# A change to a kernel

A Trainium2 kernel in raw Bass. Each change is traced through the code before it is run; then its result is given, and at the end why.

## The inputs

From the reference program:

~~~python
kernel_name = 'mk_conv_seq_d2_conv_nchw64_r4_80fe60'
~~~

The reference program's inputs, by name, type and shape:

~~~text
x: float32 [16, 16, 64, 64]
L0_conv_filt: float32 [16, 1, 9, 9]
L1_conv_weights: float32 [2304, 1]
~~~

## The kernel

This version passes the check below.

~~~python
import concourse.bass as bass
from concourse import mybir
from contextlib import ExitStack
def blur_binary_conv(nc, x, filt, weights, out):
    f32, i32, f8 = mybir.dt.float32, mybir.dt.int32, mybir.dt.float8e4
    ALU, ACT, AX = mybir.AluOpType, mybir.ActivationFunctionType, mybir.AxisListType
    B, C, H, W = x.shape
    K1 = filt.shape[2]
    K2 = 3
    CO = out.shape[1]
    PAD1 = K1 // 2
    S = 8
    NT = H // S
    NI = NT + 1
    SR, RQ = 2, 4
    GROUPS = C // 4
    PAIRS = C // 2
    HALVES = 2
    TH = NT // HALVES
    N = TH * NT * B
    STEPS = HALVES * GROUPS
    ROWS1 = 2 * S + S - 1
    ROW0 = S - 1
    PITCH = ROWS1 * S * 2
    TABLE = S * PITCH
    SLOTS = S + 2
    RUN = N // 4
    SLOT = 2 * S * RUN
    PAIR = SLOTS * SLOT
    R2, Q2 = 4, 2
    WINDOWS = 4
    GB = 4
    KINDS = 3
    MAIN, FROM_ABOVE, FROM_BELOW = range(KINDS)
    WLEN = KINDS * WINDOWS * 128
    RING, Y_RING = 4, 3
    KL = 4
    WARM_UP = 34
    COQ = 4
    table = nc.dram_tensor("filter_table", (C * TABLE,), f32)
    sign_words = nc.dram_tensor("sign_words", (HALVES * PAIRS * PAIR,), f32)
    weight_words = nc.dram_tensor("weight_words", (C * R2 * Q2 * WLEN // 4,), f32)
    ctx = ExitStack()
    with ctx:
        def sb(name, shape, dt):
            return ctx.enter_context(nc.sbuf_tensor(name, shape, dt))
        def sem(name):
            return ctx.enter_context(nc.semaphore(name))
        filt_pad = sb("filt_pad", [C, K1, 3 * S], f32)
        table_sb = sb("table_sb", [C, S, K1, S, 2], f32)
        w_in = sb("w_in", [C, CO, K2, K2], f32)
        w_out = sb("w_out", [128, C * K2 * K2], f32)
        w_abs = sb("w_abs", [128, C * K2 * K2], f32)
        w_sum = sb("w_sum", [128, 1], f32)
        scale = sb("scale", [128, 1], f32)
        w_rows = sb("w_rows", [C, R2, Q2, KINDS, WINDOWS, 128], f8)
        w_band = sb("w_band", [128, KINDS, WINDOWS, 128], f8)
        zeros = sb("zeros", [HALVES * PAIRS, SLOT], f32)
        x_raw = sb("x_raw", [128, GROUPS, NI, RQ, W], f32)
        x_edge = sb("x_edge", [128, GROUPS, 2, NI, RQ, S], f32)
        x_t = sb("x_t", [128, GROUPS, NI, NI, 32], f32)
        bands = sb("bands", [128, 2 * GROUPS, 2, 64, 2], f32)
        idle_sign = sb("idle_sign", [C, 1], f32)
        idle = sb("idle", [128, N], mybir.dt.bfloat16)
        ones_raw = sb("ones_raw", [128, 2, RQ, S], f32)
        ones_cols = sb("ones_cols", [128, 2, 32], f32)
        ones_t = sb("ones_t", [128, NI, NI], f32)
        flip_cols = sb("flip_cols", [128, NT * NT], i32)
        flip = sb("flip", [128, HALVES, TH * NT, B // 4], i32)
        sg = sb("sg", [128, HALVES, PAIRS, N], f8)
        taps = sb("taps", [128, HALVES, GB, 4, N], f8)
        y_cols = sb("y_cols", [128, Y_RING, N], f32)
        y_sb = sb("y_sb", [128, HALVES, CO // COQ, 2, S, W], f32)
        ps_a = [[ctx.enter_context(nc.psum_tensor(f"ps_a{a}{i}", [128, N], f32)) for i in range(2)]
                for a in range(2)]
        ps_b = [ctx.enter_context(nc.psum_tensor(f"ps_b{i}", [128, N], f32)) for i in range(RING)]
        filt_pad_zeroed, filt_loaded, w_loaded = sem("filt_pad_zeroed"), sem("filt_loaded"), sem("w_loaded")
        table_zeroed, table_filled, table_stored = sem("table_zeroed"), sem("table_filled"), sem("table_stored")
        pads_zeroed, edges_zeroed, edges_ready = sem("pads_zeroed"), sem("edges_zeroed"), sem("edges_ready")
        x_pool_loaded = sem("x_pool_loaded")
        x_loaded = [sem(f"x_loaded{G}") for G in range(GROUPS)]
        bands_loaded = [sem(f"bands_loaded{G}") for G in range(GROUPS)]
        tiles_ready = sem("tiles_ready")
        ones_set, ones_cut, ones_turned, ones_filled, ones_ready = (
            sem("ones_set"), sem("ones_cut"), sem("ones_turned"), sem("ones_filled"), sem("ones_ready"))
        idle_zeroed, sign_table_loaded = sem("idle_zeroed"), sem("sign_table_loaded")
        norm_done, flip_cols_ready, flip_ready = sem("norm_done"), sem("flip_cols_ready"), sem("flip_ready")
        abs_ready, sum_ready, scale_ready = sem("abs_ready"), sem("sum_ready"), sem("scale_ready")
        w_rows_zeroed, w_signs_placed, w_rows_ready = (
            sem("w_rows_zeroed"), sem("w_signs_placed"), sem("w_rows_ready"))
        w_rows_stored, w_band_loaded = sem("w_rows_stored"), sem("w_band_loaded")
        zeros_ready, slots_zeroed = sem("zeros_ready"), sem("slots_zeroed")
        sums_done, signs_taken, signs_ready = sem("sums_done"), sem("signs_taken"), sem("signs_ready")
        signs_stored = [sem(f"signs_stored{s}") for s in range(STEPS)]
        taps_pool_loaded = [sem(f"taps_pool_loaded{h}") for h in range(HALVES)]
        taps_loaded = [sem(f"taps_loaded{h}") for h in range(HALVES)]
        y_summed, y_scaled, y_turned = sem("y_summed"), sem("y_scaled"), sem("y_turned")
        sp_stored, act_stored, pool_stored = sem("sp_stored"), sem("act_stored"), sem("pool_stored")
        block = ctx.enter_context(nc.Block())
        def group(h, g):
            return [(h, g, j) for j in range(2)]
        SEAM = group(0, 0) + group(0, 1) + group(0, 2)
        LATE = group(0, 3) + [b for g in range(GB) for b in group(1, g)]
        BANKS = SEAM + LATE
        ORDER = [(0, 0), (1, 0), (0, 1), (0, 2), (1, 1), (0, 3), (1, 2), (1, 3)]
        def step(h, G):
            return ORDER.index((h, G))
        def load_x(eng, G, a, sr, u, done=None):
            p = 64 * a + 32 * sr
            first = 1 if sr == 0 else 0
            eng.dma_start(x_raw[p + u:p + 32:2, G, first:first + NT].rearrange("i t r w -> i t (r w)"),
                          bass.AP(x.tensor, ((4 * G + 2 * a + u) * H + RQ * (1 - sr)) * W,
                                  [[C * H * W, B], [S * W, NT], [1, RQ * W]])
                          ).then_inc(x_loaded[G] if done is None else done, 16)
        def filter_columns(odd, d):
            return (table_sb[:, :, :, KL * odd:KL * odd + KL, d],
                    bass.AP(filt_pad, S - 1 + S * d - 2 * (KL - 1) - odd,
                            [[K1 * 3 * S, C], [1, S], [3 * S, K1], [2, KL]]))
        def load_bands(eng, G, halves=range(2)):
            eng.wait_ge(table_zeroed, 16)
            eng.wait_ge(table_stored, 16)
            for u in range(2):
                for a in halves:
                    eng.dma_start(bands[64 * a:64 * a + 64, 2 * G + u].rearrange("k r m d -> k (r m d)"),
                                  bass.AP(table, (4 * G + 2 * a + u) * TABLE,
                                          [[2 * S, S], [PITCH, S], [1, 256]])).then_inc(bands_loaded[G], 16)
        X_PARTS = [(a, sr, u) for a in range(2) for sr in range(2) for u in range(2)]
        FIRST = 5
        def wait_x(eng, G):
            if G == 0:
                eng.wait_ge(x_pool_loaded, 16 * (8 - FIRST))
            eng.wait_ge(x_loaded[G], 16 * (8 if G else FIRST))
        def store_signs(eng, h, G, a):
            for u in range(2):
                eng.dma_start(bass.AP(sign_words, (h * PAIRS + 2 * G + a) * PAIR + SLOT + u * S * RUN,
                                      [[SLOT, S], [RUN, S], [1, RUN]]),
                              sg[64 * u:64 * u + 64, h, 2 * G + a].bitcast(f32)
                              ).then_inc(signs_stored[step(h, G)], 16)
        def load_taps(eng, h, G):
            eng.wait_ge(signs_stored[step(h, G)], 16 * 4)
            for a in range(2):
                p = 16 * (2 * G + a)
                eng.dma_start(taps[p:p + 16, h].rearrange("k g j n -> k g (j n)").bitcast(f32),
                              bass.AP(sign_words, (h * PAIRS + 2 * G + a) * PAIR,
                                      [[4 * RUN, 16], [2 * SLOT, GB], [1, 4 * RUN]])
                              ).then_inc((taps_pool_loaded if step(h, G) < STEPS - 2 else taps_loaded)[h], 16)
        STAGES = [(h, gp) for h in range(HALVES) for gp in range(2)]
        QUARTERS = [(q, tb) for q in range(COQ) for tb in range(2)]
        def store_stage(eng, h, gp, share, done):
            last = max(BANKS.index(b) for b in group(h, 2 * gp) + group(h, 2 * gp + 1))
            eng.wait_ge(y_turned, 2 * (last + 1))
            for q, tb in share:
                for tq in range(2):
                    t = TH * h + 2 * tb + tq
                    eng.dma_start(
                        bass.AP(out.tensor, (q * (CO // COQ) * H + t * S + 4 * gp) * W,
                                [[CO * H * W, B], [H * W, CO // COQ], [1, 4 * W]]),
                        y_sb[32 * q + tb:32 * q + 32:2, h, :, tq, 4 * gp:4 * gp + 4].rearrange(
                            "i c r w -> i c (r w)")).then_inc(done, 16)
        @block.sync
        def _(sp):
            sp.wait_ge(filt_pad_zeroed, 1)
            sp.dma_start(filt_pad[:, :, S - 1:S - 1 + K1], filt.rearrange("c a h w -> (c a) h w")
                         ).then_inc(filt_loaded, 16)
            for part in X_PARTS[:FIRST]:
                load_x(sp, 0, *part)
            load_bands(sp, 0, (0,))
            for part in X_PARTS[:4]:
                load_x(sp, 1, *part)
            load_bands(sp, 1, (0,))
            for part in X_PARTS[:4]:
                load_x(sp, 2, *part)
            for part in X_PARTS:
                load_x(sp, 3, *part)
            for s, (h, G) in enumerate(ORDER):
                sp.wait_ge(signs_ready, s + 1)
                store_signs(sp, h, G, 0)
            load_taps(sp, *ORDER[-1])
            for h, gp in STAGES[:-1]:
                store_stage(sp, h, gp, QUARTERS[:4], sp_stored)
            store_stage(sp, *STAGES[-1], QUARTERS[:3], sp_stored)
            sp.wait_ge(sp_stored, 16 * (3 * 8 + 6))
        @block.gpsimd
        def _(pool):
            for part in X_PARTS[FIRST:]:
                load_x(pool, 0, *part, x_pool_loaded)
            def pads(groups, n):
                nc.gpsimd.memset(x_edge[:, groups].rearrange("p g e t r q -> p (g e t r q)"), 0.0
                                 ).then_inc(edges_zeroed, 1)
                pool.wait_ge(edges_zeroed, n)
                for a in range(2):
                    p = 64 * a
                    nc.gpsimd.memset(x_raw[p:p + 32, groups, 0].rearrange("p g r w -> p g (r w)"), 0.0
                                     ).then_inc(pads_zeroed, 1)
                    nc.gpsimd.memset(x_raw[p + 32:p + 64, groups, NT].rearrange("p g r w -> p g (r w)"), 0.0
                                     ).then_inc(pads_zeroed, 1)
            def edges(G):
                wait_x(pool, G)
                pool.wait_ge(pads_zeroed, 8 if G else 4)
                nc.gpsimd.tensor_copy(x_edge[:, G, 0, :, :, PAD1:].rearrange("p t r q -> p (t r) q"),
                                      x_raw[:, G, :, :, 0:PAD1].rearrange("p t r q -> p (t r) q")
                                      ).then_inc(edges_ready, 1)
                nc.gpsimd.tensor_copy(x_edge[:, G, 1, :, :, 0:PAD1].rearrange("p t r q -> p (t r) q"),
                                      x_raw[:, G, :, :, W - PAD1:].rearrange("p t r q -> p (t r) q")
                                      ).then_inc(edges_ready, 1)
            pads(slice(0, 1), 1)
            edges(0)
            pool.dma_start(w_in[:, :, :, :].rearrange("c o y x -> c o (y x)"),
                           bass.AP(weights.tensor, 0, [[K2 * K2, C], [C * K2 * K2, CO], [1, K2 * K2]])
                           ).then_inc(w_loaded, 16)
            pool.dma_start(w_out[:, :],
                           bass.AP(weights.tensor, 0, [[C * K2 * K2, CO], [0, 128 // CO], [1, C * K2 * K2]])
                           ).then_inc(w_loaded, 16)
            pads(slice(1, GROUPS), 2)
            nc.gpsimd.memset(zeros[:, :], 0.0).then_inc(zeros_ready, 1)
            nc.gpsimd.memset(w_rows[:, :, :, :, :, :].rearrange("c r q k w m -> c (r q k w m)").bitcast(f32), 0.0
                             ).then_inc(w_rows_zeroed, 1)
            edges(1)
            load_bands(pool, 2)
            pool.wait_ge(zeros_ready, 1)
            for slot in (0, SLOTS - 1):
                pool.dma_start(bass.AP(sign_words, slot * SLOT, [[PAIR, HALVES * PAIRS], [1, SLOT]]),
                               zeros[:, :]).then_inc(slots_zeroed, 16)
            edges(2)
            load_bands(pool, 3)
            pool.wait_ge(slots_zeroed, 32)
            load_taps(pool, *ORDER[0])
            edges(3)
            load_taps(pool, *ORDER[1])
            pool.wait_ge(w_signs_placed, 16)
            for kind, to, of in ((FROM_ABOVE, 1, 3), (FROM_BELOW, 2, 0)):
                nc.gpsimd.tensor_copy(w_rows[:, to, :, kind].rearrange("c q w m -> c q (w m)"),
                                      w_rows[:, of, :, MAIN].rearrange("c q w m -> c q (w m)")
                                      ).then_inc(w_rows_ready, 1)
            pool.wait_ge(w_rows_ready, 2)
            for u in range(2):
                pool.dma_start(bass.AP(weight_words, u * Q2 * WLEN // 4,
                                       [[R2 * 2 * Q2 * WLEN // 4, PAIRS], [2 * Q2 * WLEN // 4, R2],
                                        [1, Q2 * WLEN // 4]]),
                               w_rows[u::2].rearrange("c r q k w m -> c r (q k w m)").bitcast(f32)
                               ).then_inc(w_rows_stored, 16)
            pool.wait_ge(w_rows_stored, 32)
            pool.dma_start(w_band[:, :, :, :].rearrange("p k w m -> p (k w m)").bitcast(f32),
                           bass.AP(weight_words, 0, [[WLEN // 4, 128], [1, WLEN // 4]])
                           ).then_inc(w_band_loaded, 16)
            for s in range(2, STEPS - 2):
                load_taps(pool, *ORDER[s])
            for h, gp in STAGES[:-1]:
                store_stage(pool, h, gp, QUARTERS[4:], pool_stored)
            store_stage(pool, *STAGES[-1], QUARTERS[3:6], pool_stored)
            pool.wait_ge(pool_stored, 16 * (3 * 8 + 6))
        @block.vector
        def _(dve):
            nc.vector.memset(filt_pad[:, :, :], 0.0).then_inc(filt_pad_zeroed, 1)
            nc.vector.memset(idle[:, :].bitcast(f32), 0.0).then_inc(idle_zeroed, 1)
            dve.wait_ge(filt_loaded, 16)
            for d in range(2):
                nc.vector.tensor_copy(*filter_columns(0, d)).then_inc(table_filled, 1)
            def turn(G, rows=slice(0, NI)):
                wait_x(dve, G)
                dve.wait_ge(pads_zeroed, 8 if G else 4)
                nc.vector.transpose(x_t[:, G, 1:NT, rows],
                                    x_raw[:, G, rows, :, PAD1:W - PAD1].rearrange("p t r (j q) -> p j (t r) q", q=S)
                                    ).then_inc(tiles_ready, 1)
                dve.wait_ge(edges_ready, 2 * G + 2)
                for e in range(2):
                    nc.vector.transpose(x_t[:, G, e * NT, rows],
                                        x_edge[:, G, e, rows].rearrange("p t r q -> p t (r q)")
                                        ).then_inc(tiles_ready, 1)
            def ones():
                nc.vector.memset(ones_raw[:, :, :, :], 1.0).then_inc(ones_set, 1)
                dve.wait_ge(ones_set, 1)
                nc.vector.memset(ones_raw[:, 0, :, 0:PAD1], 0.0).then_inc(ones_cut, 1)
                nc.vector.memset(ones_raw[:, 1, :, PAD1:], 0.0).then_inc(ones_cut, 1)
                dve.wait_ge(ones_cut, 2)
                nc.vector.transpose(ones_cols[:, :, :], ones_raw[:, :, :, :].rearrange("p e r q -> p e (r q)")
                                    ).then_inc(ones_turned, 1)
                nc.vector.memset(ones_t[:, :, :], 1.0).then_inc(ones_turned, 1)
                dve.wait_ge(ones_turned, 2)
                for e in range(2):
                    nc.vector.tensor_copy(ones_t[:, e * NT], ones_cols[:, e, 0:NI]).then_inc(ones_filled, 1)
                dve.wait_ge(ones_filled, 2)
                nc.vector.memset(ones_t[0:32, :, 0], 0.0).then_inc(ones_ready, 1)
                nc.vector.memset(ones_t[32:64, :, NT], 0.0).then_inc(ones_ready, 1)
            def flips():
                dve.wait_ge(norm_done, 1)
                nc.vector.tensor_scalar(flip_cols[:, :], ps_b[0][:, 0:NT * NT], 0.0, -2139062144.0,
                                        ALU.is_lt, ALU.mult).then_inc(flip_cols_ready, 1)
                dve.wait_ge(flip_cols_ready, 1)
                nc.vector.tensor_copy(flip[:, :, :, :].rearrange("p h t w -> p (h t) w"),
                                      flip_cols[:, :, None].to_broadcast([128, NT * NT, B // 4])
                                      ).then_inc(flip_ready, 1)
                dve.wait_ge(flip_ready, 1)
            def weight_scales():
                dve.wait_ge(w_loaded, 32)
                nc.vector.scalar_tensor_tensor(out=w_abs[:, :], in0=w_out[:, :], scalar=-1.0,
                                               in1=w_out[:, :], op0=ALU.mult, op1=ALU.max
                                               ).then_inc(abs_ready, 1)
                dve.wait_ge(abs_ready, 1)
                nc.vector.reduce_sum(w_sum[:, :], w_abs[:, :], axis=AX.X).then_inc(sum_ready, 1)
                dve.wait_ge(sum_ready, 1)
                nc.vector.tensor_scalar(scale[:, :], w_sum[:, :], 1.0 / (C * K2 * K2), None, ALU.mult
                                        ).then_inc(scale_ready, 1)
            def divide(s):
                h, G = ORDER[s]
                dve.wait_ge(signs_taken, 2 * s + 2)
                pair = sg[:, h, 2 * G:2 * G + 2].bitcast(i32)
                nc.vector.tensor_tensor(
                    pair, pair,
                    flip[:, h].rearrange("p t w -> p (t w)")[:, None, :].to_broadcast([128, 2, N // 4]),
                    ALU.bitwise_xor).then_inc(signs_ready, 1)
            def turn_back(b, h, g, j):
                dve.wait_ge(y_scaled, b + 1)
                for tq in range(2):
                    nc.vector.transpose(
                        y_sb[:, h, :, tq, 2 * g:2 * g + 2].rearrange("p c r (t j k) -> p t c r j k", j=2, k=4)[
                            :, :, :, :, j],
                        y_cols[:, b % Y_RING].rearrange("p (b q t i) -> p q t i b", b=2, q=2, t=NT)[:, tq]
                    ).then_inc(y_turned, 1)
            turn(0, slice(0, TH + 1))
            ones()
            turn(0, slice(TH + 1, NI))
            turn(1)
            flips()
            divide(0)
            divide(1)
            turn(2)
            divide(2)
            turn(3)
            divide(3)
            weight_scales()
            for s in range(4, STEPS):
                divide(s)
            for b, bank in enumerate(BANKS):
                turn_back(b, *bank)
        @block.scalar
        def _(act_e):
            act_e.wait_ge(idle_zeroed, 1)
            act_e.dma_start(bass.AP(table, 0, [[PITCH, C * S], [PITCH - ROW0 * 2 * S, 2], [1, ROW0 * 2 * S]]),
                            idle[:, 0:2 * 2 * ROW0 * 2 * S].bitcast(f32).rearrange("p (e n) -> p e n", e=2)
                            ).then_inc(table_zeroed, 16)
            nc.scalar.activation(idle_sign[:, :], idle[0:C, 0:1], ACT.Sign).then_inc(sign_table_loaded, 1)
            act_e.wait_ge(filt_loaded, 16)
            for d in range(2):
                to, of = filter_columns(1, d)
                nc.scalar.activation(to, of, ACT.Copy).then_inc(table_filled, 1)
            act_e.wait_ge(table_filled, 4)
            act_e.dma_start(bass.AP(table, ROW0 * 2 * S, [[TABLE, C], [PITCH, S], [1, K1 * 2 * S]]),
                            table_sb[:, :, :, :, :].rearrange("c q r k d -> c q (r k d)")).then_inc(table_stored, 16)
            load_bands(act_e, 0, (1,))
            for part in X_PARTS[4:]:
                load_x(act_e, 1, *part)
            load_bands(act_e, 1, (1,))
            for part in X_PARTS[4:]:
                load_x(act_e, 2, *part)
            def place_weight_signs():
                act_e.wait_ge(w_loaded, 32)
                act_e.wait_ge(w_rows_zeroed, 1)
                for rho in range(2):
                    for kappa in range(4):
                        for first in range(2):
                            s = first + kappa + 1
                            taps_x = slice(0, K2, 2) if first == 0 else slice(1, 2)
                            nw = 2 - first
                            rows = w_rows[:, :, s % 2, MAIN, s // 2:s // 2 + nw, 4 * rho + kappa::8]
                            r0 = R2 - 1 - rho
                            nc.scalar.activation(
                                rows[:, r0 - K2 + 1:r0 + 1].rearrange("c r w o -> c w r o"),
                                w_in[:, :, ::-1, taps_x].rearrange("c o y x -> c x y o"),
                                ACT.Sign, saturate=False).then_inc(w_signs_placed, 1)
            def take_signs(s):
                h, G = ORDER[s]
                for a in range(2):
                    act_e.wait_ge(sums_done, 2 * s + a + 1)
                    nc.scalar.activation(sg[:, h, 2 * G + a], ps_a[a][s % 2][:, :], ACT.Sign, saturate=False
                                         ).then_inc(signs_taken, 1)
            def send_signs(s):
                act_e.wait_ge(signs_ready, s + 1)
                store_signs(act_e, *ORDER[s], 1)
            def scale_sums(b):
                act_e.wait_ge(y_summed, b + 1)
                if b >= Y_RING:
                    act_e.wait_ge(y_turned, 2 * (b - Y_RING + 1))
                nc.scalar.activation(y_cols[:, b % Y_RING], ps_b[b % RING][:, :], ACT.Copy, scale=scale[:, 0:1]
                                     ).then_inc(y_scaled, 1)
            for s in range(STEPS):
                take_signs(s)
                send_signs(s)
                if s == 0:
                    place_weight_signs()
            load_taps(act_e, *ORDER[-2])
            act_e.wait_ge(scale_ready, 1)
            for b in range(len(BANKS)):
                scale_sums(b)
            store_stage(act_e, *STAGES[-1], QUARTERS[6:], act_stored)
            act_e.wait_ge(act_stored, 16 * 4)
        @block.tensor
        def _(pe):
            def blur(s):
                h, G = ORDER[s]
                if h == 0:
                    pe.wait_ge(bands_loaded[G], 16 * 4)
                    pe.wait_ge(tiles_ready, 3 * G + 6 if G else 3)
                elif G == 0:
                    pe.wait_ge(tiles_ready, 6)
                if s >= 2:
                    pe.wait_ge(signs_taken, 2 * (s - 2) + 2)
                shifts = [(dr, dc) for dr in range(2) for dc in range(2)]
                for i, (dr, dc) in enumerate(shifts):
                    for a in range(2):
                        rows = slice(64 * a, 64 * a + 64)
                        for u in range(2):
                            last = nc.tensor.matmul(
                                ps_a[a][s % 2][64 * u:64 * u + 64, :],
                                bands[rows, 2 * G + u, dr, :, dc],
                                x_t[rows, G, dc:dc + NT, TH * h + dr:TH * h + dr + TH, u::2].rearrange(
                                    "p j t i -> p t j i"),
                                start=(i == 0), stop=(i == len(shifts) - 1))
                        if i == len(shifts) - 1:
                            last.then_inc(sums_done, 1)
            def norm():
                pe.wait_ge(ones_ready, 2)
                for i, (dr, dc) in enumerate([(dr, dc) for dr in range(2) for dc in range(2)]):
                    for u in range(2):
                        last = nc.tensor.matmul(
                            ps_b[0][64 * u:64 * u + 64, 0:NT * NT], bands[0:64, 0, dr, :, dc],
                            ones_t[0:64, dc:dc + NT, dr:dr + NT].rearrange("p j t -> p t j"),
                            start=(i == 0), stop=(i == 3))
                last.then_inc(norm_done, 1)
            def window(j, w):
                col = 2 * j - 1 + w
                if col < 0:
                    return col % 4, slice(1, NT), slice(0, NT - 1)
                if col > 3:
                    return col % 4, slice(0, NT - 1), slice(1, NT)
                return col, slice(0, NT), slice(0, NT)
            def bank_sums(b, h, g, j):
                if b >= RING:
                    pe.wait_ge(y_scaled, b - RING + 1)
                elif b == 0:
                    pe.wait_ge(flip_ready, 1)
                bank = ps_b[b % RING][:, :].rearrange("m (t j i) -> m t j i", t=TH, j=NT)
                more = []
                if g == 0:
                    more.append((FROM_ABOVE, h, GB - 1, slice(1, TH), slice(0, TH - 1)))
                    if h == 1:
                        more.append((FROM_ABOVE, 0, GB - 1, slice(0, 1), slice(TH - 1, TH)))
                if g == GB - 1:
                    more.append((FROM_BELOW, h, 0, slice(0, TH - 1), slice(1, TH)))
                    if h == 0:
                        more.append((FROM_BELOW, 1, 0, slice(TH - 1, TH), slice(0, 1)))
                order = (1, 2, 0, 3)
                for w in order:
                    col, o, r = window(j, w)
                    last = nc.tensor.matmul(
                        bank[:, :, o], w_band[:, MAIN, w],
                        taps[:, h, GB - 1 - g, KL - 1 - col].rearrange("k (t j i) -> k t j i", t=TH, j=NT)[:, :, r],
                        start=(w == order[0]), stop=(w == order[-1] and not more), skip_group_check=True)
                for kind, h2, g2, to, of in more:
                    for w in order:
                        col, o, r = window(j, w)
                        last = nc.tensor.matmul(
                            bank[:, to, o], w_band[:, kind, w],
                            taps[:, h2, GB - 1 - g2, KL - 1 - col].rearrange("k (t j i) -> k t j i", t=TH, j=NT)[:, of, r],
                            start=False, stop=(w == order[-1] and to == more[-1][3]), skip_group_check=True)
                last.then_inc(y_summed, 1)
            def warm_up():
                pe.wait_ge(idle_zeroed, 1)
                for _ in range(WARM_UP):
                    nc.tensor.matmul(ps_b[RING - 1][:, :], idle[:, 0:128], idle[:, :], start=True, stop=True)
            warm_up()
            blur(0)
            norm()
            for s in range(1, STEPS):
                blur(s)
            pe.wait_ge(w_band_loaded, 16)
            pe.wait_ge(taps_pool_loaded[0], 16 * PAIRS)
            for b, bank in enumerate(SEAM):
                bank_sums(b, *bank)
            pe.wait_ge(taps_pool_loaded[1], 16 * (PAIRS - 4))
            pe.wait_ge(taps_loaded[1], 16 * 4)
            for b, bank in enumerate(LATE):
                bank_sums(len(SEAM) + b, *bank)
_INS = ["x", "L0_conv_filt", "L1_conv_weights"]
def kernel(**inputs):
    import numpy as _np
    import concourse.bacc as _bacc
    from concourse import mybir as _mybir
    from concourse.bass_utils import run_bass_kernel_spmd as _run
    nc = _bacc.Bacc("TRN2", target_bir_lowering=False, num_devices=1)
    arrays, args = {}, []
    for name in _INS:
        a = _np.ascontiguousarray(inputs[name])
        arrays[f"in_{name}_dram"] = a
        args.append(nc.dram_tensor(f"in_{name}_dram", a.shape, _mybir.dt.from_np(a.dtype), kind="ExternalInput").ap())
    dt = _mybir.dt.from_np(_np.dtype("float32"))
    args.append(nc.dram_tensor("out_0_dram", inputs["x"].shape, dt, kind="ExternalOutput").ap())
    blur_binary_conv(nc, *args)
    r = _run(nc, [arrays], core_ids=[0])
    return r.results[0]["out_0_dram"]
~~~

## The check

Each version is built for the chip and then run in the instruction-level simulator with its race detector on. The run must end, and the outputs must be finite and agree with the reference within bounds. A version can fail by a data race, a semaphore race, a deadlock, NaN or inf, wrong values, a read of memory that it has not written, or a refusal by the build. The simulator fills memory that was never written with NaN and refuses most reads of bytes that still belong to an earlier tile. The race detector takes semaphore waits and drains, with what follows from them, as order. Queue order serves between TensorE's matmuls and transposes, except in the row-tile case below; on another engine it does not order a compute instruction's write after an earlier compute instruction's read, whatever the distance. It also counts as data races, when nothing orders them, two engines on one PSUM bank and 32-partition quadrant, reads included; two matmuls from different row tiles of one tiling mode into one bank and quadrant; and two Pool instructions in which different Q7 cores both read or both write the same 16 partitions, the cores being counted from each operand's start partition. A wait on an engine's compute instruction covers its earlier compute instructions. Most reads of SBUF or PSUM bytes last written under another tensor's name are refused, padding included.

## Change 1, to the kernel above

~~~diff
--- before.py
+++ after.py
@@ -46,6 +46,7 @@
             return ctx.enter_context(nc.sbuf_tensor(name, shape, dt))
         def sem(name):
             return ctx.enter_context(nc.semaphore(name))
+        filt_sb = sb("filt_sb", [C, K1, K1], f32)
         filt_pad = sb("filt_pad", [C, K1, 3 * S], f32)
         table_sb = sb("table_sb", [C, S, K1, S, 2], f32)
         w_in = sb("w_in", [C, CO, K2, K2], f32)
@@ -74,11 +75,11 @@
         ps_a = [[ctx.enter_context(nc.psum_tensor(f"ps_a{a}{i}", [128, N], f32)) for i in range(2)]
                 for a in range(2)]
         ps_b = [ctx.enter_context(nc.psum_tensor(f"ps_b{i}", [128, N], f32)) for i in range(RING)]
-        filt_pad_zeroed, filt_loaded, w_loaded = sem("filt_pad_zeroed"), sem("filt_loaded"), sem("w_loaded")
+        filt_pad_zeroed, filt_padded, filt_loaded, w_loaded = sem("filt_pad_zeroed"), sem("filt_padded"), sem("filt_loaded"), sem("w_loaded")
         table_zeroed, table_filled, table_stored = sem("table_zeroed"), sem("table_filled"), sem("table_stored")
         pads_zeroed, edges_zeroed, edges_ready = sem("pads_zeroed"), sem("edges_zeroed"), sem("edges_ready")
-        x_pool_loaded = sem("x_pool_loaded")
         x_loaded = [sem(f"x_loaded{G}") for G in range(GROUPS)]
+        first_bands_loaded = sem("first_bands_loaded")
         bands_loaded = [sem(f"bands_loaded{G}") for G in range(GROUPS)]
         tiles_ready = sem("tiles_ready")
         ones_set, ones_cut, ones_turned, ones_filled, ones_ready = (
@@ -105,31 +106,26 @@
         ORDER = [(0, 0), (1, 0), (0, 1), (0, 2), (1, 1), (0, 3), (1, 2), (1, 3)]
         def step(h, G):
             return ORDER.index((h, G))
-        def load_x(eng, G, a, sr, u, done=None):
+        def load_x(eng, G, a, sr, u):
             p = 64 * a + 32 * sr
             first = 1 if sr == 0 else 0
             eng.dma_start(x_raw[p + u:p + 32:2, G, first:first + NT].rearrange("i t r w -> i t (r w)"),
                           bass.AP(x.tensor, ((4 * G + 2 * a + u) * H + RQ * (1 - sr)) * W,
                                   [[C * H * W, B], [S * W, NT], [1, RQ * W]])
-                          ).then_inc(x_loaded[G] if done is None else done, 16)
+                          ).then_inc(x_loaded[G], 16)
         def filter_columns(odd, d):
             return (table_sb[:, :, :, KL * odd:KL * odd + KL, d],
                     bass.AP(filt_pad, S - 1 + S * d - 2 * (KL - 1) - odd,
                             [[K1 * 3 * S, C], [1, S], [3 * S, K1], [2, KL]]))
-        def load_bands(eng, G, halves=range(2)):
+        def load_bands(eng, G, halves=range(2), done=None):
             eng.wait_ge(table_zeroed, 16)
             eng.wait_ge(table_stored, 16)
             for u in range(2):
                 for a in halves:
                     eng.dma_start(bands[64 * a:64 * a + 64, 2 * G + u].rearrange("k r m d -> k (r m d)"),
                                   bass.AP(table, (4 * G + 2 * a + u) * TABLE,
-                                          [[2 * S, S], [PITCH, S], [1, 256]])).then_inc(bands_loaded[G], 16)
-        X_PARTS = [(a, sr, u) for a in range(2) for sr in range(2) for u in range(2)]
-        FIRST = 5
-        def wait_x(eng, G):
-            if G == 0:
-                eng.wait_ge(x_pool_loaded, 16 * (8 - FIRST))
-            eng.wait_ge(x_loaded[G], 16 * (8 if G else FIRST))
+                                          [[2 * S, S], [PITCH, S], [1, 256]])
+                                  ).then_inc(bands_loaded[G] if done is None else done, 16)
         def store_signs(eng, h, G, a):
             for u in range(2):
                 eng.dma_start(bass.AP(sign_words, (h * PAIRS + 2 * G + a) * PAIR + SLOT + u * S * RUN,
@@ -159,31 +155,28 @@
                             "i c r w -> i c (r w)")).then_inc(done, 16)
         @block.sync
         def _(sp):
-            sp.wait_ge(filt_pad_zeroed, 1)
-            sp.dma_start(filt_pad[:, :, S - 1:S - 1 + K1], filt.rearrange("c a h w -> (c a) h w")
-                         ).then_inc(filt_loaded, 16)
-            for part in X_PARTS[:FIRST]:
-                load_x(sp, 0, *part)
-            load_bands(sp, 0, (0,))
-            for part in X_PARTS[:4]:
-                load_x(sp, 1, *part)
-            load_bands(sp, 1, (0,))
-            for part in X_PARTS[:4]:
-                load_x(sp, 2, *part)
-            for part in X_PARTS:
-                load_x(sp, 3, *part)
+            sp.dma_start(filt_sb[:, :, :], filt.rearrange("c a h w -> (c a) h w")).then_inc(filt_loaded, 16)
+            for G in range(GROUPS):
+                for a in range(2):
+                    for sr in range(2):
+                        for u in range(2):
+                            load_x(sp, G, a, sr, u)
             for s, (h, G) in enumerate(ORDER):
                 sp.wait_ge(signs_ready, s + 1)
                 store_signs(sp, h, G, 0)
             load_taps(sp, *ORDER[-1])
             for h, gp in STAGES[:-1]:
-                store_stage(sp, h, gp, QUARTERS[:4], sp_stored)
+                store_stage(sp, h, gp, QUARTERS[:3], sp_stored)
             store_stage(sp, *STAGES[-1], QUARTERS[:3], sp_stored)
-            sp.wait_ge(sp_stored, 16 * (3 * 8 + 6))
+            sp.wait_ge(sp_stored, 16 * (3 * 6 + 6))
         @block.gpsimd
         def _(pool):
-            for part in X_PARTS[FIRST:]:
-                load_x(pool, 0, *part, x_pool_loaded)
+            pool.dma_start(w_in[:, :, :, :].rearrange("c o y x -> c o (y x)"),
+                           bass.AP(weights.tensor, 0, [[K2 * K2, C], [C * K2 * K2, CO], [1, K2 * K2]])
+                           ).then_inc(w_loaded, 16)
+            pool.dma_start(w_out[:, :],
+                           bass.AP(weights.tensor, 0, [[C * K2 * K2, CO], [0, 128 // CO], [1, C * K2 * K2]])
+                           ).then_inc(w_loaded, 16)
             def pads(groups, n):
                 nc.gpsimd.memset(x_edge[:, groups].rearrange("p g e t r q -> p (g e t r q)"), 0.0
                                  ).then_inc(edges_zeroed, 1)
@@ -195,7 +188,7 @@
                     nc.gpsimd.memset(x_raw[p + 32:p + 64, groups, NT].rearrange("p g r w -> p g (r w)"), 0.0
                                      ).then_inc(pads_zeroed, 1)
             def edges(G):
-                wait_x(pool, G)
+                pool.wait_ge(x_loaded[G], 16 * 8)
                 pool.wait_ge(pads_zeroed, 8 if G else 4)
                 nc.gpsimd.tensor_copy(x_edge[:, G, 0, :, :, PAD1:].rearrange("p t r q -> p (t r) q"),
                                       x_raw[:, G, :, :, 0:PAD1].rearrange("p t r q -> p (t r) q")
@@ -204,29 +197,17 @@
                                       x_raw[:, G, :, :, W - PAD1:].rearrange("p t r q -> p (t r) q")
                                       ).then_inc(edges_ready, 1)
             pads(slice(0, 1), 1)
-            edges(0)
-            pool.dma_start(w_in[:, :, :, :].rearrange("c o y x -> c o (y x)"),
-                           bass.AP(weights.tensor, 0, [[K2 * K2, C], [C * K2 * K2, CO], [1, K2 * K2]])
-                           ).then_inc(w_loaded, 16)
-            pool.dma_start(w_out[:, :],
-                           bass.AP(weights.tensor, 0, [[C * K2 * K2, CO], [0, 128 // CO], [1, C * K2 * K2]])
-                           ).then_inc(w_loaded, 16)
             pads(slice(1, GROUPS), 2)
             nc.gpsimd.memset(zeros[:, :], 0.0).then_inc(zeros_ready, 1)
-            nc.gpsimd.memset(w_rows[:, :, :, :, :, :].rearrange("c r q k w m -> c (r q k w m)").bitcast(f32), 0.0
-                             ).then_inc(w_rows_zeroed, 1)
-            edges(1)
-            load_bands(pool, 2)
+            load_bands(pool, 0, (0,))
+            edges(0)
+            load_bands(pool, 1)
             pool.wait_ge(zeros_ready, 1)
             for slot in (0, SLOTS - 1):
                 pool.dma_start(bass.AP(sign_words, slot * SLOT, [[PAIR, HALVES * PAIRS], [1, SLOT]]),
                                zeros[:, :]).then_inc(slots_zeroed, 16)
-            edges(2)
-            load_bands(pool, 3)
-            pool.wait_ge(slots_zeroed, 32)
-            load_taps(pool, *ORDER[0])
-            edges(3)
-            load_taps(pool, *ORDER[1])
+            edges(1)
+            load_bands(pool, 2)
             pool.wait_ge(w_signs_placed, 16)
             for kind, to, of in ((FROM_ABOVE, 1, 3), (FROM_BELOW, 2, 0)):
                 nc.gpsimd.tensor_copy(w_rows[:, to, :, kind].rearrange("c q w m -> c q (w m)"),
@@ -239,25 +220,32 @@
                                         [1, Q2 * WLEN // 4]]),
                                w_rows[u::2].rearrange("c r q k w m -> c r (q k w m)").bitcast(f32)
                                ).then_inc(w_rows_stored, 16)
+            edges(2)
+            load_bands(pool, 3)
             pool.wait_ge(w_rows_stored, 32)
             pool.dma_start(w_band[:, :, :, :].rearrange("p k w m -> p (k w m)").bitcast(f32),
                            bass.AP(weight_words, 0, [[WLEN // 4, 128], [1, WLEN // 4]])
                            ).then_inc(w_band_loaded, 16)
-            for s in range(2, STEPS - 2):
+            pool.wait_ge(slots_zeroed, 32)
+            load_taps(pool, *ORDER[0])
+            edges(3)
+            for s in range(1, STEPS - 2):
                 load_taps(pool, *ORDER[s])
             for h, gp in STAGES[:-1]:
-                store_stage(pool, h, gp, QUARTERS[4:], pool_stored)
+                store_stage(pool, h, gp, QUARTERS[3:], pool_stored)
             store_stage(pool, *STAGES[-1], QUARTERS[3:6], pool_stored)
-            pool.wait_ge(pool_stored, 16 * (3 * 8 + 6))
+            pool.wait_ge(pool_stored, 16 * (3 * 10 + 6))
         @block.vector
         def _(dve):
             nc.vector.memset(filt_pad[:, :, :], 0.0).then_inc(filt_pad_zeroed, 1)
             nc.vector.memset(idle[:, :].bitcast(f32), 0.0).then_inc(idle_zeroed, 1)
             dve.wait_ge(filt_loaded, 16)
+            nc.vector.tensor_copy(filt_pad[:, :, S - 1:S - 1 + K1], filt_sb[:, :, :]).then_inc(filt_padded, 1)
+            dve.wait_ge(filt_padded, 1)
             for d in range(2):
                 nc.vector.tensor_copy(*filter_columns(0, d)).then_inc(table_filled, 1)
             def turn(G, rows=slice(0, NI)):
-                wait_x(dve, G)
+                dve.wait_ge(x_loaded[G], 16 * 8)
                 dve.wait_ge(pads_zeroed, 8 if G else 4)
                 nc.vector.transpose(x_t[:, G, 1:NT, rows],
                                     x_raw[:, G, rows, :, PAD1:W - PAD1].rearrange("p t r (j q) -> p j (t r) q", q=S)
@@ -317,8 +305,10 @@
                             :, :, :, :, j],
                         y_cols[:, b % Y_RING].rearrange("p (b q t i) -> p q t i b", b=2, q=2, t=NT)[:, tq]
                     ).then_inc(y_turned, 1)
+            ones()
+            nc.vector.memset(w_rows[:, :, :, :, :, :].rearrange("c r q k w m -> c (r q k w m)").bitcast(f32), 0.0
+                             ).then_inc(w_rows_zeroed, 1)
             turn(0, slice(0, TH + 1))
-            ones()
             turn(0, slice(TH + 1, NI))
             turn(1)
             flips()
@@ -340,19 +330,14 @@
                             idle[:, 0:2 * 2 * ROW0 * 2 * S].bitcast(f32).rearrange("p (e n) -> p e n", e=2)
                             ).then_inc(table_zeroed, 16)
             nc.scalar.activation(idle_sign[:, :], idle[0:C, 0:1], ACT.Sign).then_inc(sign_table_loaded, 1)
-            act_e.wait_ge(filt_loaded, 16)
+            act_e.wait_ge(filt_padded, 1)
             for d in range(2):
                 to, of = filter_columns(1, d)
                 nc.scalar.activation(to, of, ACT.Copy).then_inc(table_filled, 1)
             act_e.wait_ge(table_filled, 4)
             act_e.dma_start(bass.AP(table, ROW0 * 2 * S, [[TABLE, C], [PITCH, S], [1, K1 * 2 * S]]),
                             table_sb[:, :, :, :, :].rearrange("c q r k d -> c q (r k d)")).then_inc(table_stored, 16)
-            load_bands(act_e, 0, (1,))
-            for part in X_PARTS[4:]:
-                load_x(act_e, 1, *part)
-            load_bands(act_e, 1, (1,))
-            for part in X_PARTS[4:]:
-                load_x(act_e, 2, *part)
+            load_bands(act_e, 0, (1,), first_bands_loaded)
             def place_weight_signs():
                 act_e.wait_ge(w_loaded, 32)
                 act_e.wait_ge(w_rows_zeroed, 1)
@@ -383,11 +368,10 @@
                     act_e.wait_ge(y_turned, 2 * (b - Y_RING + 1))
                 nc.scalar.activation(y_cols[:, b % Y_RING], ps_b[b % RING][:, :], ACT.Copy, scale=scale[:, 0:1]
                                      ).then_inc(y_scaled, 1)
+            place_weight_signs()
             for s in range(STEPS):
                 take_signs(s)
                 send_signs(s)
-                if s == 0:
-                    place_weight_signs()
             load_taps(act_e, *ORDER[-2])
             act_e.wait_ge(scale_ready, 1)
             for b in range(len(BANKS)):
@@ -399,7 +383,9 @@
             def blur(s):
                 h, G = ORDER[s]
                 if h == 0:
-                    pe.wait_ge(bands_loaded[G], 16 * 4)
+                    if G == 0:
+                        pe.wait_ge(first_bands_loaded, 16 * 2)
+                    pe.wait_ge(bands_loaded[G], 16 * (4 if G else 2))
                     pe.wait_ge(tiles_ready, 3 * G + 6 if G else 3)
                 elif G == 0:
                     pe.wait_ge(tiles_ready, 6)
~~~

### Trace

**Step 1. Hunks in order.**
- New SBUF tensor `filt_sb` [C, K1, K1].
- New semaphore `filt_padded`; `x_pool_loaded` is gone; new `first_bands_loaded`.
- `load_x` loses its `done` argument and `load_bands` gains one. `wait_x`, `X_PARTS` and `FIRST` are gone.
- SP: the wait on `filt_pad_zeroed` is removed. The filter goes to `filt_sb`, all 32 x loads sit here, and the store share becomes `QUARTERS[:3]`.
- Pool: weight loads move first, both `pads` calls run early, and the `w_rows` memset leaves. Band loads, `edges` and `load_taps` are reordered, and the share becomes `QUARTERS[3:]`.
- DVE: new copy `filt_sb` to `filt_pad`; `ones()` comes first; the `w_rows` memset arrives.
- ACT: waits on `filt_padded`, loads only bands 0 half 1, and runs `place_weight_signs` before the step loop.
- PE: `blur` waits on two band semaphores for G = 0.

**Step 2. Sizes.** The patterns give B = 16, C = CO = 16, H = W = 64, NT = 8, TH = 4, N = 512. The zero tail of the table starts at PITCH - 112 = 256 = (7 + K1)*16, so K1 = 9. `filt_sb` costs 9*9*4 = 324 bytes per partition. Large tensors: x_raw 36864, x_edge 9216, x_t 41472, bands 8192, sg 8192, taps 16384, y_cols 6144, y_sb 32768, w_rows 12288, zeros 8192, table_sb 4608. With the small ones this is near 192,000 bytes, well under 208 KiB. The copy moves fp32 SBUF to SBUF on 16 partitions, both operands starting at partition 0, so it is legal.

**Step 3. x loads.** Every group receives 8 DMAs from SP on `x_loaded[G]`, which is 128. `edges` and `turn` both wait `16 * 8`. The count closes for G = 0, 1 and 3 alike. The pads write x_raw rows 0 or NT on partitions where the loads write the other eight rows, so they are disjoint.

**Step 4. Pads.** `pads(slice(0,1),1)` gives `edges_zeroed` 1 and `pads_zeroed` 4; the second call waits `edges_zeroed` 2 and then gives 8. Can group 1 increments meet the wait for 4 early? The Pool wait on `edges_zeroed` 2 covers its earlier instructions, so the first four pads are complete before the next four begin. `edges(0)` waits 4 and the others wait 8; x_edge was zeroed before those pads. Sound.

**Step 5. Bands.** For G = 0 Pool issues half 0: two DMAs, `bands_loaded[0]` = 32. ACT issues half 1: two DMAs, `first_bands_loaded` = 32. `blur(0)` waits exactly these. Groups 1, 2 and 3 get four DMAs each from Pool, 64, matching `16 * 4`. `load_bands` waits on the table semaphores, which depend only on DVE and ACT.

**Step 6. w_rows.** DVE memsets it and increments `w_rows_zeroed`. ACT waits 1 before writing signs. Pool waits `w_signs_placed` 16 (2*4*2 activations) before its copies, so the zeros are ordered through ACT. `w_loaded` 32 comes from the first two Pool DMAs. `ones()` waits only on DVE's own semaphores, so ACT is not held in a cycle.

**Step 7. Cycle hunt.** Pool's `edges(1)` needs only x and Pool's own pads. Its wait for 16 placed signs needs ACT, which has only the table work ahead. `edges(2)` and bands 3 follow. `load_taps(pool, *ORDER[0])` needs `signs_stored[0]` at 64: two DMAs from SP and two from ACT. Those need `divide(0)`, which follows `turn(0)`, `turn(1)` and `flips()`. `flips` needs `norm`, which needs `blur(0)` and `ones_ready`. None needs `edges(3)`. After it, `edges(3)` releases `turn(3)`, then `divide(3)` and the rest. No cycle appears.

**Step 8. Zero slots in DRAM.** Taps loads read slots 0 and 9 of `sign_words`. Are the ACT and SP loads ordered after `slots_zeroed`? Pool waits 32 before `edges(3)`; `turn(3)` waits `edges_ready` 8; `divide(6)` and `divide(7)` follow on DVE, and their signs gate `signs_stored[6]` and `signs_stored[7]`. The chain holds. Pool taps counts: h = 0 steps 0, 2, 3, 5 give 8 DMAs, 128; h = 1 steps 1 and 4 give 4 DMAs, 64. Both match PE's waits.

**Step 9. Stores.** SP: 3 stages of 6 plus 6, which is 24 as awaited. Pool: 3 stages of 10 plus 6, which is 36. ACT: 4. All 8 quarters are covered in each stage.

**Step 10. filt_pad.** The removed line `sp.wait_ge(filt_pad_zeroed, 1)` ordered the zeroing before the filter landed in its middle. Now DVE runs `nc.vector.memset(filt_pad[:, :, :], 0.0).then_inc(filt_pad_zeroed, 1)`, a memset of `idle`, then `dve.wait_ge(filt_loaded, 16)`, then `tensor_copy(filt_pad[:, :, S - 1:S - 1 + K1], filt_sb[:, :, :])`. Columns 7 to 15 of every row are written by both memset and copy. Does `filt_loaded` imply the memset finished? The SP DMA that raises it has no wait at all before it and touches only `filt_sb`, so it does not. A search for any wait on `filt_pad_zeroed` finds none. `idle_zeroed` is awaited by ACT and PE, but neither feeds anything back to DVE before the copy.

**Step 11. Can the DVE queue supply that order?** The check takes waits and drains as order and grants queue order to TensorE. The wait on `filt_loaded` is not a drain of DVE. The Trainium skill's Vector page says the pipeline flush after an op is not a data-visibility fence, though it reports that one intervening op removed the stale reads it measured. The `idle` memset is one such op, so the silicon would probably give right values. The detector's rule names write after read explicitly and leaves some doubt for write after write at a distance. Read strictly, the two writes are unordered.

**Step 12. Readers of filt_pad.** DVE and ACT both wait `filt_padded` 1, which covers the memset too, so reads are ordered after both writes. The only open pair is memset against copy.

**Step 13. Weighing.** Counts, space, the DRAM chain and progress all hold. The one fault found is the overlapping pair of DVE writes to `filt_pad` with no wait between, present on every schedule and met near the start. The forecast is a data race, with some chance that the intervening memset satisfies the detector.

Verdict before the run: it fails with a data race (chance of passing: 33 in 100).

### Result

The version failed with a data race.

~~~text
RaceCondition: Single-core race (core 0)
WRITE(filt_pad) without proper synchronization with prior op WRITE(filt_pad) which is DVE instruction #1, but this WRITE is only synchronized with DVE instructions through #0.
Prior Instruction I-269 : DVE Memset out=[dt.float32@filt_pad_set:[[216, 16], [1, 216]]] mode=Const constant=0  update:S[filt_pad_zeroed]++1
Current Instruction I-272 : DVE TensorCopy wait:S[filt_loaded]>=16 out=[dt.float32@filt_pad_set+7:[[216, 16], [24, 9], [1, 9]]] in=[dt.float32@filt_sb_set:[[81, 16], [1, 81]]]  update:S[filt_padded]++1
~~~

## Trying a fix

Step 10 found it: I-269 is the `filt_pad` memset, DVE #1, and I-272 the copy, ordered only through #0. The copy needs a `filt_pad_zeroed` wait. Adjacent `pads` calls and `edges(0)` similarly lack waits: cores 0 and 2 write partitions 32-47, cured by `pads_zeroed` 4 and 8.

~~~diff
--- before.py
+++ after.py
@@ -190,5 +190,5 @@
             def edges(G):
                 pool.wait_ge(x_loaded[G], 16 * 8)
-                pool.wait_ge(pads_zeroed, 8 if G else 4)
+                pool.wait_ge(pads_zeroed, 8)
                 nc.gpsimd.tensor_copy(x_edge[:, G, 0, :, :, PAD1:].rearrange("p t r q -> p (t r) q"),
                                       x_raw[:, G, :, :, 0:PAD1].rearrange("p t r q -> p (t r) q")
@@ -198,4 +198,5 @@
                                       ).then_inc(edges_ready, 1)
             pads(slice(0, 1), 1)
+            pool.wait_ge(pads_zeroed, 4)
             pads(slice(1, GROUPS), 2)
             nc.gpsimd.memset(zeros[:, :], 0.0).then_inc(zeros_ready, 1)
@@ -241,4 +242,5 @@
             nc.vector.memset(idle[:, :].bitcast(f32), 0.0).then_inc(idle_zeroed, 1)
             dve.wait_ge(filt_loaded, 16)
+            dve.wait_ge(filt_pad_zeroed, 1)
             nc.vector.tensor_copy(filt_pad[:, :, S - 1:S - 1 + K1], filt_sb[:, :, :]).then_inc(filt_padded, 1)
             dve.wait_ge(filt_padded, 1)
~~~

The DVE wait orders the memset before the copy. On Pool, the first four pads finish before the next `x_edge` memset, and all eight before `edges(0)`. Every awaited increment is issued earlier on the same engine, so no cycle arises, and no space is added. The remaining risk is a fault in the reordered work that this early race hid; the counts and the DRAM chain recount correctly. Chance of passing: 90 in 100.

The patched version passed the check.

The patched version passed; it was not run on a chip. The run confirms that the DVE pair is now ordered, and the patch cures that fault. The two Pool changes were never tested alone, so neither is proven necessary by a run, though the Q7 rule asks for both. What is given up is the possible overlap of the second `x_edge` memset with the first four pads, and of `edges(0)` with the last four. The rest of change 1 stays.

## Why change 1 failed

The rule that decides the case comes from the check: among compute instructions, queue order serves only between TensorE's matmuls and transposes, the row-tile case apart, so two overlapping DVE writes need a completion wait or a drain, even with the `idle` memset between them. Before the change, `sp.wait_ge(filt_pad_zeroed, 1)` stood before a DMA into `filt_pad`, and the reads waited for that DMA.

Whether a chip would suffer is unclear. The Trainium skill's VectorE page calls the flush no visibility fence. Its measurement is of stale reads after a write, which one intervening op removed; the pair here is a write after a write.

The trace in hindsight. Steps 10 and 11 decided it, with the right cause. The result settles step 11's doubt: write after write on DVE is reported.

Step 4's "Sound." is false. Under the check's Q7 rule, `x_raw[p + 32:p + 64, ...]` with p = 0 has core 0 on partitions 32 to 47. The next `x_edge` memset covers 128 partitions from start 0, so core 2 writes them, with no wait between. The `edges(0)` copies meet the later pads the same way, since they wait for 4 of 8. Formerly `edges(0)` waited for the first four pads before the second `pads` call, and `edges(1)` waited for all eight. The patched version closes both with waits for 4 and 8. This second fault is likely, not shown by a run: the failing run stopped at the first. Step 13's "The one fault found" missed it.

Step 5's "depend only on DVE and ACT" leaves out SP's filter DMA, which raises `filt_loaded`; that DMA waits for nothing, so no deadlock follows.

To carry over. When a DMA that waited on a memset is replaced by a copy on the memset's own engine, check that a completion wait or a drain still orders the two writes. When Pool blocks are moved together, recount the Q7 cores from the operands' start partitions for each pair with no wait between them, neighbouring or not.
